# A change to a kernel

A Trainium2 kernel in Tile for eight cores. Each change is traced through the code before it is run; then its result is given, and at the end why.

## The inputs

From the reference program:

~~~python
kernel_name = 'mk_adaln_d1_jaxref_r4_969ac7'
_drawn_inputs = setup_float32
def setup_float32(seed: int=0):
    np.random.seed(seed)
    _w = jnp.asarray
    def _L0_attn_setup():
        import jax, jax.numpy as jnp
        import numpy as np
        HIDDEN = 512
        NUM_HEADS = 16
        HEAD_DIM = HIDDEN // NUM_HEADS
        RANK = 64
        BATCH = 1
        SEQ = 512
        key = jax.random.key(0)
        k1, k2, k3, k4, k5 = jax.random.split(key, 5)
        s_in = 0.02
        return {'hidden_states': jax.random.normal(k1, (BATCH, SEQ, HIDDEN), jnp.float32), 'Wq': jax.random.normal(k2, (RANK, HIDDEN), jnp.float32) * s_in, 'Wk': jax.random.normal(k3, (RANK, HIDDEN), jnp.float32) * s_in, 'Wv': jax.random.normal(k4, (HIDDEN, HIDDEN), jnp.float32) * s_in, 'Wo': jax.random.normal(k5, (HIDDEN, HIDDEN), jnp.float32) * s_in}
    _L0_attn_in = _L0_attn_setup()
    def _L0_ffn_setup():
        import math
        import jax, jax.numpy as jnp
        import numpy as np
        DIM = 512
        RANK = 8
        B, T = (4, 1024)
        def _orthogonal(key, n):
            a = jax.random.normal(key, (n, n), dtype=jnp.float32)
            q, r = jnp.linalg.qr(a)
            q = q * jnp.sign(jnp.diagonal(r))[None, :]
            return q
        key = jax.random.key(0)
        kx, kf = jax.random.split(key)
        x = jax.random.normal(kx, (B, T, DIM), dtype=jnp.float32)
        fkeys = jax.random.split(kf, RANK)
        factors = jnp.stack([_orthogonal(fkeys[r], DIM) * (r + 1) ** (-0.5) for r in range(RANK)])
        bias = jnp.zeros((DIM,), dtype=jnp.float32)
        return {'x': x, 'factors': factors, 'bias': bias}
    _L0_ffn_in = _L0_ffn_setup()
    _L0_c = _w((lambda *s: np.random.randn(*s).astype(np.float32) * 0.05)(4, 512))
    _L0_wmod = _w((lambda *s: np.random.randn(*s).astype(np.float32) * 0.05)(512, 6 * 512) * 512 ** (-0.5))
    _d = {'L0_attn_hidden_states': _L0_attn_in['hidden_states'], 'L0_attn_Wq': _L0_attn_in['Wq'], 'L0_attn_Wk': _L0_attn_in['Wk'], 'L0_attn_Wv': _L0_attn_in['Wv'], 'L0_attn_Wo': _L0_attn_in['Wo'], 'L0_ffn_factors': _L0_ffn_in['factors'], 'L0_ffn_bias': _L0_ffn_in['bias'], 'L0_c': _L0_c, 'L0_wmod': _L0_wmod}
    _x0 = _d['L0_attn_hidden_states']
    _d['L0_attn_hidden_states'] = jax.random.normal(jax.random.fold_in(jax.random.key(0), 1), (4, 1024, 512), dtype=_x0.dtype)
    del _x0
    return _d
def setup_float32(seed=0):
    import zlib
    import numpy as np
    out = dict(_drawn_inputs(seed))
    spreads = {'L0_ffn_bias': (0.0, 0.877)}
    factors = {'L0_attn_Wq': 7.96, 'L0_attn_Wk': 7.449, 'L0_attn_Wv': 7.243, 'L0_attn_Wo': 7.234}
    for name, (base, spread) in spreads.items():
        noise = np.random.default_rng([zlib.crc32(name.encode()), seed]).standard_normal(out[name].shape)
        drawn = base * np.exp(spread * noise) if base else spread * noise
        out[name] = jnp.asarray(drawn.astype(out[name].dtype))
    for name, factor in factors.items():
        out[name] = (out[name] * factor).astype(out[name].dtype)
    return out
def setup_inputs():
    return {k: jnp.asarray(v).astype(jnp.bfloat16) for k, v in setup_float32(0).items()}
~~~

## The kernel

This version passes the check below.

~~~python
from concourse import bass, mybir
from concourse.libnrt import (
    PhysicalAddress,
    get_dma_mask_from_physical,
    logical_to_physical_core_id,
)
from concourse.kernels.custom_comms.operand import DstId, remote_transfer
from concourse.masks import make_identity
F32 = mybir.dt.float32
BF16 = mybir.dt.bfloat16
F16 = mybir.dt.float16
ALU = mybir.AluOpType
ACTF = mybir.ActivationFunctionType
ET = mybir.EngineType
AX = mybir.AxisListType
P = 128
D = 512
EPS = 1e-5
MAX_SCALE = 64.0
def input_shard_spec():
    cores = ("core_a", "core_b", "hbm")
    return {
        "L0_attn_hidden_states": (("core_a", "core_b"), "hbm", None),
        "L0_attn_Wo": (("core_b", "hbm"), None),
        "L0_ffn_factors": (None, ("core_b", "hbm"), None),
        "L0_wmod": (None, cores),
    }
class Route:
    def __init__(self, arm):
        self.arm = arm
        self.rank = arm.logical % 8
        self.first = arm.logical - self.rank
    def phys(self, rank):
        return logical_to_physical_core_id(self.first + rank, self.arm.node_id_4)
    def mask(self, rank):
        return get_dma_mask_from_physical(self.arm.pa.phys, self.phys(rank))
    def mask_between(self, src, dst):
        return get_dma_mask_from_physical(self.phys(src), self.phys(dst))
    def dst(self, rank):
        pa = PhysicalAddress.from_phys(self.phys(rank))
        return DstId(rid=pa.rid, pnc=pa.pnc)
    def die_masks(self):
        first = self.rank - self.rank % 4
        taken, res = 0, {}
        for k in sorted(
            range(first, first + 4), key=lambda k: (bin(self.mask(k)).count("1"), k)
        ):
            free = self.mask(k) & ~taken
            mine = [e for e in range(16) if free >> e & 1][:4]
            assert len(mine) == 4
            res[k] = sum(1 << e for e in mine)
            taken |= res[k]
        return res
def arms(tc, engines):
    for arm in tc.SwitchCoreId(engines, n=256):
        yield Route(arm)
def kernel(tc, ins, outs):
    nc = tc.nc
    with (
        tc.sbuf_pool(name="const", bufs=1) as cp,
        tc.sbuf_pool(name="work", bufs=2) as wp,
        tc.psum_pool(name="ps", bufs=1) as pp,
        tc.manual_schedule(
            engines={ET.PE, ET.Activation, ET.DVE, ET.Pool, ET.SP}
        ),
    ):
        build(tc, nc, ins, outs[0], cp, wp, pp)
def build(tc, nc, ins, out, cp, wp, pp):
    def ps(tag, shape, dt, name):
        return pp.tile(shape, dt, name=name, tag=tag)
    def sb(shape, dt, name):
        return cp.tile(shape, dt, name=name)
    c_sb = sb([4, D], BF16, "c_sb")
    x_sb = sb([P, 4, D], BF16, "x_sb")
    wm_sb = sb([P, 4, 384], BF16, "wm_sb")
    wqk_sb = sb([P, D], BF16, "wqk_sb")
    wo_sb = sb([P, D], BF16, "wo_sb")
    wv_sb = sb([P, 4, D], BF16, "wv_sb")
    f_sb = sb([P, 8, D], BF16, "f_sb")
    bias_sb = sb([P, D], BF16, "bias_sb")
    x_in = ins["L0_attn_hidden_states"]
    nc.scalar.dma_start(out=c_sb[:], in_=ins["L0_c"][:, :])
    nc.sync.dma_start(out=x_sb[:, 0, :], in_=x_in[0, 0:P, :])
    nc.sync.dma_start(
        out=wm_sb[:], in_=ins["L0_wmod"][:, :].rearrange("(t p) c -> p t c", p=P)
    )
    for t in range(1, 4):
        nc.sync.dma_start(out=x_sb[:, t, :], in_=x_in[0, t * P : (t + 1) * P, :])
    nc.sync.dma_start(out=wqk_sb[0:64, :], in_=ins["L0_attn_Wq"][:, :])
    nc.sync.dma_start(out=wqk_sb[64:128, :], in_=ins["L0_attn_Wk"][:, :])
    nc.sync.dma_start(out=wo_sb[:], in_=ins["L0_attn_Wo"][:, :])
    for h in range(2):
        nc.sync.dma_start(
            out=wv_sb[:, :, h * 256 : (h + 1) * 256],
            in_=ins["L0_attn_Wv"][:, h * 256 : (h + 1) * 256].rearrange("(t p) d -> p t d", p=P),
        )
    id_b = sb([P, P], BF16, "id_b")
    id_h = sb([P, P], F16, "id_h")
    ones_row = sb([1, P], F16, "ones_row")
    ones_col = sb([P, 1], BF16, "ones_col")
    ones_sq = sb([P, P], BF16, "ones_sq")
    mhalf = sb([P, 4], F32, "mhalf")
    wake = sb([1, 1], F32, "wake")
    make_identity(nc, id_b[:])
    nc.vector.memset(wake[:], 0.0)
    nc.vector.memset(ones_row[:], 1.0)
    nc.vector.memset(ones_col[:], 1.0)
    nc.vector.memset(mhalf[:], -0.5)
    nc.vector.memset(ones_sq[:], 1.0)
    nc.scalar.activation(wake[:], wake[:], ACTF.Exp)
    nc.vector.tensor_copy(id_h[:], id_b[:])
    zeros = sb([P, D], BF16, "zeros")
    nc.vector.memset(zeros[:], 0.0)
    def spin(n):
        for _ in range(n):
            nc.tensor.matmul(idle_ps[:], lhsT=id_b[:], rhs=zeros[:], start=True, stop=True)
    def load_factors(lo, hi):
        nc.vector.memset(f_sb[0:1, lo:hi, 0:1], 0.0)
        for g in range(lo, hi, 2):
            nc.sync.dma_start(
                out=f_sb[:, g : g + 2, :],
                in_=ins["L0_ffn_factors"][g : g + 2, :, :].rearrange("r d e -> d r e"),
            )
    mrow = sb([1, 3072], F16, "mrow")
    grow = sb([1, 3072], BF16, "grow")
    wvo = sb([P, 4, 4, P], BF16, "wvo")
    fsum = sb([P, 4, D], BF16, "fsum")
    ka = [sb([65, D], F16, f"ka{h}") for h in range(2)]
    vp = [sb([P, 4, D], BF16, f"vp{h}") for h in range(2)]
    recv = sb([P, 8, 4, D], BF16, "recv")
    qa = sb([65, D], F16, "qa")
    for h in range(2):
        nc.vector.memset(ka[h][64:65, :], MAX_SCALE)
    idle_ps = ps("x", [P, D], F32, "idle_ps")
    shared = [mrow, grow, wvo, fsum, ka[1], vp[1], recv]
    with tc.collective(
        replica_groups=[list(range(8))], shared_outs=[s[:] for s in shared], sems=14
    ) as cc:
        s_mod, s_g, s_wvo, s_f, s_k = cc.sems[0:5]
        s_v = cc.sems[5:9]
        s_o = cc.sems[9:14]
        spin(3)
        ct_ps = ps("r", [P, 4, 4], BF16, "ct_ps")
        for t in range(4):
            nc.tensor.transpose(
                ct_ps[:, t, :], c_sb[:, t * P : (t + 1) * P], id_b[0:4, 0:4]
            )
        ce = sb([P, 4, 4], F32, "ce")
        sct = sb([P, 4, 4, 2], BF16, "sct")
        nc.scalar.activation(ce[:], ct_ps[:], ACTF.Exp, scale=-1.0)
        st = sb([P, 4, 6], F32, "st")
        ag = sb([P, 4, 2], F32, "ag")
        rstd = sb([P, 4], F32, "rstd")
        ve = sb([P, 4], F32, "ve")
        xn = sb([P, 4, D], F16, "xn")
        xt = sb([P, 4, D], F16, "xt")
        def stats(t):
            nc.vector.bn_stats(st[:, t, :], x_sb[:, t, :])
            nc.vector.bn_aggr(ag[:, t, :], st[:, t, :])
        def rsq(sl):
            nc.vector.tensor_scalar_add(ve[:, sl], ag[:, sl, 1], EPS)
            nc.gpsimd.tensor_tensor(
                out=rstd[:, sl], in0=ve[:, sl], in1=mhalf[:, sl], op=ALU.pow
            )
        def norm(t):
            nc.vector.tensor_scalar(
                out=xn[:, t, :], in0=x_sb[:, t, :], scalar1=ag[:, t, 0:1],
                scalar2=rstd[:, t : t + 1], op0=ALU.subtract, op1=ALU.mult,
            )
        def xpose(t, tag, eng):
            tp = ps(tag, [P, 4, P], F16, f"tp{t}")
            for dt in range(4):
                nc.tensor.transpose(tp[:, dt, :], xn[:, t, dt * P : (dt + 1) * P], id_h[:])
            o = xt[:, :, t * P : (t + 1) * P]
            if eng is nc.scalar:
                nc.scalar.copy(o, tp[:])
            else:
                nc.vector.tensor_copy(o, tp[:])
        stats(0)
        nc.vector.tensor_scalar_add(ce[:], ce[:], 1.0)
        nc.vector.reciprocal(ce[:], ce[:])
        for k in range(2):
            nc.vector.tensor_tensor(out=sct[:, :, :, k], in0=ct_ps[:], in1=ce[:], op=ALU.mult)
        spin(2)
        m_ps = ps("y", [8, 384], F32, "m_ps")
        for t in range(4):
            nc.tensor.matmul(
                m_ps[:], lhsT=sct[:, t, :, :].rearrange("p b k -> p (b k)"),
                rhs=wm_sb[:, t, :], start=t == 0, stop=t == 3,
            )
        spin(2)
        nc.vector.bn_stats(st[:, 1, :], x_sb[:, 1, :])
        nc.vector.bn_stats(st[:, 2, :], x_sb[:, 2, :])
        nc.vector.bn_aggr(ag[:, 1, :], st[:, 1, :])
        rsq(slice(0, 2))
        load_factors(0, 8)
        nc.vector.bn_stats(st[:, 3, :], x_sb[:, 3, :])
        nc.vector.bn_aggr(ag[:, 2, :], st[:, 2, :])
        mv = sb([8, 384], F16, "mv")
        mg = sb([8, 384], BF16, "mg")
        nc.scalar.copy(mv[:], m_ps[:])
        nc.scalar.copy(mg[:], m_ps[:])
        for src, dst, sem in ((mv, mrow, s_mod), (mg, grow, s_g)):
            inc = cc.remote_dma_broadcast_einops(
                dst[:], src[:], remote_sem=sem, rearrange="R S c -> S () (R c)"
            )
            cc.wait_inc(sem, inc, acquire=[dst[:]])
        nc.vector.bn_aggr(ag[:, 3, :], st[:, 3, :])
        rsq(slice(2, 4))
        wot = sb([P, 4, P], BF16, "wot")
        wot_ps = ps("s", [P, 4, P], BF16, "wot_ps")
        for ft in range(4):
            nc.tensor.transpose(wot_ps[:, ft, :], wo_sb[:, ft * P : (ft + 1) * P], id_b[:])
        nc.scalar.copy(wot[:], wot_ps[:])
        wqkt = sb([P, 4, P], BF16, "wqkt")
        wq_ps = ps("r", [P, 4, P], BF16, "wq_ps")
        for t in range(4):
            nc.tensor.transpose(wq_ps[:, t, :], wqk_sb[:, t * P : (t + 1) * P], id_b[:])
        nc.scalar.copy(wqkt[:], wq_ps[:])
        norm(0)
        norm(1)
        wvo_ps = ps("y", [P, 4, P], F32, "wvo_ps")
        def fuse(dts):
            for dt in dts:
                for ft in range(4):
                    nc.tensor.matmul(
                        wvo_ps[:, dt, :], lhsT=wv_sb[:, ft, dt * P : (dt + 1) * P],
                        rhs=wot[:, ft, :], start=ft == 0, stop=ft == 3,
                    )
        one = ones_row[0:1, 0:1]
        mc_ps = ps("r", [P, 6, 4], F32, "mc_ps")
        def columns(k, ch, row, unit):
            for t in range(4):
                o = ch * D + t * P
                nc.tensor.matmul(
                    mc_ps[:, k, t : t + 1], lhsT=row[0:1, o : o + P], rhs=unit,
                    start=True, stop=True,
                )
        fuse((0, 1))
        xpose(0, "t", nc.scalar)
        norm(2)
        norm(3)
        xpose(1, "o", nc.scalar)
        columns(0, 1, mrow, one)
        columns(1, 0, mrow, one)
        fuse((2, 3))
        mcol = sb([P, 4, 4], F32, "mcol")
        msh = sb([P, 4], F16, "msh")
        nc.vector.tensor_scalar_add(mcol[:, 0, :], mc_ps[:, 0, :], 1.0)
        nc.vector.tensor_copy(msh[:], mc_ps[:, 1, :])
        nc.vector.tensor_copy(mcol[:, 1, :], mc_ps[:, 1, :])
        wvo_my = sb([P, 4, P], BF16, "wvo_my")
        nc.scalar.copy(wvo_my[:], wvo_ps[:])
        def send(pairs):
            for rt in arms(tc, [ET.Pool]):
                for to, src, dst, sem in pairs:
                    if to == "die":
                        masks = rt.die_masks()
                    else:
                        masks = {rt.rank ^ 1: rt.mask(rt.rank ^ 1)}
                    cc.remote_dma_fused(
                        [
                            remote_transfer(
                                dst_ids=[rt.dst(k)], dma_engine_mask=masks[k],
                                remote_sem=sem.sem, src=src, dst=dst(rt),
                            )
                            for k in masks
                        ]
                    )
        send([("die", wvo_my[:], lambda rt: wvo[:, rt.rank % 4, :, :], s_wvo)])
        cc.wait_inc(s_wvo, 16, acquire=[wvo[:]])
        wqm = sb([P, 4, P], F16, "wqm")
        for t in range(4):
            nc.vector.tensor_scalar(
                out=wqm[:, t, :], in0=wqkt[:, t, :], scalar1=mcol[:, 0, t : t + 1],
                scalar2=None, op0=ALU.mult,
            )
        qb_ps = ps("s", [P, 1], F32, "qb_ps")
        for t in range(4):
            nc.tensor.matmul(
                qb_ps[:], lhsT=wqkt[:, t, :], rhs=msh[:, t : t + 1], start=t == 0, stop=t == 3
            )
        qb = sb([P, 1], F32, "qb")
        nc.vector.tensor_copy(qb[:], qb_ps[:])
        xpose(2, "x", nc.vector)
        xpose(3, "t", nc.scalar)
        gr = sb([P, 2, 4], F32, "gr")
        gs = sb([P, 2, 4], F32, "gs")
        gc = sb([P, 2, 4], F32, "gc")
        qk_ps = [ps(tag, [P, 256], F32, f"qk_ps{tag}") for tag in ("o", "y")]
        def queries(h):
            for dt in range(4):
                nc.tensor.matmul(
                    qk_ps[h][:], lhsT=wqm[:, dt, :], rhs=xt[:, dt, h * 256 : (h + 1) * 256],
                    start=dt == 0, stop=dt == 3,
                )
        queries(0)
        columns(2, 4, mrow, one)
        columns(3, 3, mrow, one)
        columns(4, 2, grow, ones_col[0:1, :])
        columns(5, 5, grow, ones_col[0:1, :])
        queries(1)
        ht = sb([P, 4, D], F16, "ht")
        def mod(dt):
            nc.vector.tensor_scalar(
                out=ht[:, dt, :], in0=xt[:, dt, :], scalar1=mcol[:, 0, dt : dt + 1],
                scalar2=mcol[:, 1, dt : dt + 1], op0=ALU.mult, op1=ALU.add,
            )
        g_bc = [sb([P, D], BF16, f"g_bc{k}") for k in range(2)]
        diag = [sb([P, 4, P], BF16, f"diag{k}") for k in range(2)]
        def diags(k, eng):
            for t in range(4):
                eng.tensor_scalar(
                    out=diag[k][:, t, :], in0=id_b[:], scalar1=gc[:, k, t : t + 1],
                    scalar2=None, op0=ALU.mult,
                )
        def spread(k):
            g_ps = ps("r", [P, 4, P], F32, f"g_ps{k}")
            nc.tensor.matmul(g_ps[:], lhsT=ones_sq[:], rhs=diag[k][:], start=True, stop=True)
            nc.scalar.copy(g_bc[k][:], g_ps[:].rearrange("p a b -> p (a b)"))
        def evac_act(dst, lo, h):
            nc.scalar.activation(
                dst[0:64, h * 256 : (h + 1) * 256], qk_ps[h][lo : lo + 64, :], ACTF.Identity,
                bias=qb[lo : lo + 64, :],
            )
        def evac_dve(dst, lo, h):
            nc.vector.tensor_scalar(
                out=dst[0:64, h * 256 : (h + 1) * 256], in0=qk_ps[h][lo : lo + 64, :],
                scalar1=qb[lo : lo + 64, :], scalar2=None, op0=ALU.add,
            )
        def mod_act(dt):
            nc.scalar.activation(
                ht[:, dt, :], xt[:, dt, :], ACTF.Identity, bias=mcol[:, 1, dt : dt + 1],
                scale=mcol[:, 0, dt : dt + 1],
            )
        evac_act(ka[0], 64, 0)
        mod(0)
        mod_act(3)
        nc.vector.tensor_copy(gr[:], mc_ps[:, 4:6, :])
        nc.vector.scalar_tensor_tensor(
            out=gc[:], in0=gr[:], scalar=-1.0, in1=gr[:], op0=ALU.mult, op1=ALU.max
        )
        nc.vector.tensor_scalar(
            out=gs[:], in0=gr[:], scalar1=0.0, scalar2=-0.5, op0=ALU.is_ge, op1=ALU.add
        )
        nc.vector.tensor_scalar(
            out=gc[:], in0=gc[:], scalar1=0.25, scalar2=2.0, op0=ALU.max, op1=ALU.mult
        )
        nc.vector.tensor_tensor(out=gc[:], in0=gc[:], in1=gs[:], op=ALU.mult)
        evac_dve(ka[0], 64, 1)
        send([("peer", ka[0][0:64, :], lambda rt: ka[1][0:64, :], s_k)])
        cc.wait_inc(s_k, 16, acquire=[ka[1][0:64, :]])
        nc.vector.memset(bias_sb[0:1, 0:1], 0.0)
        nc.sync.dma_start(
            out=bias_sb[:], in_=ins["L0_ffn_bias"][:].unsqueeze(0).to_broadcast([P, D])
        )
        mod(1)
        mod_act(2)
        diags(0, nc.vector)
        evac_act(qa, 0, 0)
        evac_act(qa, 0, 1)
        for k, add in ((2, 1.0), (3, 0.0)):
            nc.vector.tensor_scalar(
                out=mcol[:, k, :], in0=mc_ps[:, k, :], scalar1=add, scalar2=8.0 ** -0.5,
                op0=ALU.add, op1=ALU.mult,
            )
        diags(1, nc.gpsimd)
        cbsb = sb([P, 4, P], F16, "cbsb")
        def cb_rows():
            nc.gpsimd.tensor_scalar(
                out=cbsb[:, :, 0:64], in0=mcol[:, 2, :].unsqueeze(2).to_broadcast([P, 4, 64]),
                scalar1=1.0 / D, scalar2=None, op0=ALU.mult,
            )
            nc.gpsimd.tensor_copy(
                cbsb[:, :, 64:128], mcol[:, 3, :].unsqueeze(2).to_broadcast([P, 4, 64])
            )
        f4 = sb([P, 4, D], F16, "f4")
        f2 = sb([P, 2, D], F16, "f2")
        f_my = sb([P, D], BF16, "f_my")
        def add(out_ap, a, b):
            nc.vector.tensor_tensor(out=out_ap, in0=a, in1=b, op=ALU.add)
        v_t = {}
        def project(t):
            v_ps = v_t[t] = ps("txyx"[t], [P, 4, P], F32, f"v_ps{t}")
            for dt in range(4):
                nc.tensor.matmul(
                    v_ps[:], lhsT=ht[:, dt, t * P : (t + 1) * P], rhs=wvo[:, :, dt, :],
                    start=dt == 0, stop=dt == 3,
                )
        def values(t):
            if t not in v_t:
                project(t)
            nc.vector.tensor_tensor(
                out=vp[0][:, t, :], in0=v_t[t][:].rearrange("p a b -> p (a b)"), in1=g_bc[0][:],
                op=ALU.mult,
            )
        def send_values(ts):
            send(
                [
                    ("peer", vp[0][:, t, :], (lambda rt, t=t: vp[1][:, t, :]), s_v[t])
                    for t in ts
                ]
            )
            for t in ts:
                cc.wait_inc(s_v[t], 16, acquire=[vp[1][:, t, :]])
        s_t = {}
        nms, pts, o_t, r_t, x2s, x2bs, rs2s, h2s = {}, {}, {}, {}, {}, {}, {}, {}
        def scores(i):
            s_ps = ps("s", [P, 2, D], F32, f"s_ps{i}")
            for h in range(2):
                nc.tensor.matmul(
                    s_ps[:, h, :], lhsT=qa[0:64, i * P : (i + 1) * P], rhs=ka[h][0:64, :],
                    start=True, stop=True,
                )
            s_t[i] = s_ps
        def row_max(i):
            nm = nms[i] = wp.tile([P, 1], BF16, name="nm")
            nc.vector.tensor_reduce(
                out=nm[:], in_=s_t[i][:], axis=AX.XY, op=ALU.max, negate=True
            )
        def shift(i):
            row = s_t[i][0:1, 0, 0:P]
            nc.tensor.matmul(row, lhsT=nms[i][:], rhs=id_b[:], start=True, stop=True)
            nc.scalar.mul(qa[64:65, i * P : (i + 1) * P], row, 1.0 / MAX_SCALE)
        def probs(i):
            t_ps = ps("t", [P, 8, P], F32, f"t_ps{i}")
            for jt in range(8):
                nc.tensor.matmul(
                    t_ps[:, jt, :], lhsT=ka[jt // 4][:, (jt % 4) * P : (jt % 4 + 1) * P],
                    rhs=qa[:, i * P : (i + 1) * P], start=True, stop=True,
                )
            pt = wp.tile([P, 8, P], BF16, name="pt")
            nc.scalar.activation(pt[:], t_ps[:], ACTF.Exp)
            pts[i] = pt
        def attend(i, jts, cols=None):
            if i not in r_t:
                r_t[i] = ps("r", [P, 1], F32, f"r_ps{i}")[:]
            if (i, cols) not in o_t:
                o_t[i, cols] = ps("s" if cols == 0 else "o", [P, D], F32, f"o_ps{i}_{cols}")
            sl = slice(0, D) if cols is None else slice(cols * 256, cols * 256 + 256)
            for jt in jts:
                if cols != 1:
                    nc.tensor.matmul(
                        r_t[i], lhsT=pts[i][:, jt, :], rhs=ones_col[:],
                        start=jt == 0, stop=jt == 7,
                    )
                nc.tensor.matmul(
                    o_t[i, cols][:, sl], lhsT=pts[i][:, jt, :], rhs=vp[jt // 4][:, jt % 4, sl],
                    start=jt == 0, stop=jt == 7,
                )
        rinvs = {}
        def resid(i, cols=None):
            sl = slice(0, D) if cols is None else slice(cols * 256, cols * 256 + 256)
            if i not in x2s:
                rinvs[i] = wp.tile([P, 1], F32, name="rinv")
                nc.vector.reciprocal(rinvs[i][:], r_t[i])
                x2s[i] = wp.tile([P, D], F16, name="x2", bufs=3)
            nc.vector.scalar_tensor_tensor(
                out=x2s[i][:, sl], in0=o_t[i, cols][:, sl], scalar=rinvs[i][:],
                in1=x_sb[:, i, sl], op0=ALU.mult, op1=ALU.add,
            )
        st2s = {}
        def stats2(i, parts=1):
            if i not in st2s:
                st2s[i] = wp.tile([P, 2, 6], F32, name="st2")
            ag2 = wp.tile([P, 2], F32, name="ag2")
            ve2 = wp.tile([P, 1], F32, name="ve2")
            rs2 = wp.tile([P, 1], F32, name="rs2")
            if parts == 1:
                nc.vector.bn_stats(st2s[i][:, 0, :], x2s[i][:])
            else:
                nc.vector.bn_stats(st2s[i][:, 1, :], x2s[i][:, 256:512])
            nc.vector.bn_aggr(ag2[:], st2s[i][:, 0:parts, :])
            nc.vector.tensor_scalar_add(ve2[:], ag2[:, 1:2], EPS)
            nc.gpsimd.tensor_tensor(out=rs2[:], in0=ve2[:], in1=mhalf[:, 0:1], op=ALU.pow)
            rs2s[i] = rs2
        def rest(i, cols=slice(0, D)):
            if i not in x2bs:
                x2bs[i] = wp.tile([P, D], F32, name="x2b", bufs=3)
            nc.gpsimd.tensor_tensor(
                out=x2bs[i][:, cols], in0=x2s[i][:, cols], in1=b1_bc[:, cols], op=ALU.add
            )
        def turn(i, dts=range(4), tag="x"):
            t2 = ps(tag, [P, 4, P], F16, f"t2_{i}_{dts[0]}")
            if i not in h2s:
                h2s[i] = wp.tile([P, 4, P], F16, name="h2")
            lo, hi = dts[0], dts[-1] + 1
            for dt in dts:
                nc.tensor.transpose(t2[:, dt, :], x2s[i][:, dt * P : (dt + 1) * P], id_h[:])
            nc.scalar.copy(h2s[i][:, lo:hi, :], t2[:, lo:hi, :])
        outr = out[:, :, :].rearrange("b (h t p) d -> (b h) t p d", h=2, t=4)
        def mix(i, y, dts, cols=slice(0, D)):
            for dt in dts:
                nc.tensor.matmul(
                    y[:, cols], lhsT=h2s[i][:, dt, :], rhs=fc[:, dt, cols],
                    start=dt == 0, stop=dt == 3,
                )
        def finish(i, y, cols=slice(0, D)):
            nc.vector.scalar_tensor_tensor(
                out=recv[:, 0, i, cols], in0=y[:, cols], scalar=rs2s[i][:],
                in1=x2bs[i][:, cols], op0=ALU.mult, op1=ALU.add,
            )
        def gather(i, parts):
            for rt in arms(tc, [ET.Pool]):
                for cols, sem in parts if rt.rank else ():
                    cc.remote_dma_fused(
                        [
                            remote_transfer(
                                dst_ids=[rt.dst(0)], dma_engine_mask=rt.mask(0),
                                remote_sem=sem.sem, src=recv[:, 0, i, cols],
                                dst=recv[:, rt.rank, i, cols],
                            )
                        ]
                    )
        def store(pieces):
            for rt in arms(tc, [ET.Pool, ET.SP]):
                for i, cols, sem in () if rt.rank else pieces:
                    n = sum(bin(rt.mask_between(s, 0)).count("1") for s in range(1, 8))
                    cc.wait_inc(sem, n, acquire=[recv[:, 1:, i, cols]])
                    nc.sync.dma_start(
                        out=outr[:, i, :, cols].rearrange("r p d -> p r d"),
                        in_=recv[:, :, i, cols],
                    )
        def ffn(i):
            y = ps("y", [P, D], F32, f"y_ps{i}")
            mix(i, y, range(4))
            finish(i, y)
            gather(i, [(full, s_o[i])])
        full, left, right = slice(0, D), slice(0, 256), slice(256, D)
        fs = sb([P, 4, D], BF16, "fs")
        fc = sb([P, 4, D], BF16, "fc")
        cm = sb([P, D], BF16, "cm")
        bb = sb([P, D], F32, "bb")
        b1_bc = sb([P, D], F32, "b1_bc")
        def gain(t):
            if t < 2:
                nc.scalar.mul(fs[:, t, :], fsum[:, t, :], mcol[:, 2, t : t + 1])
            else:
                nc.vector.tensor_scalar(
                    out=fs[:, t, :], in0=fsum[:, t, :], scalar1=mcol[:, 2, t : t + 1],
                    scalar2=None, op0=ALU.mult,
                )
        project(0)
        spread(0)
        scores(0)
        for h in range(2):
            g = h * 4
            add(f4[:, h * 2 : h * 2 + 2, :], f_sb[:, g : g + 2, :], f_sb[:, g + 2 : g + 4, :])
        add(f2[:], f4[:, 0:2, :], f4[:, 2:4, :])
        add(f_my[:], f2[:, 0, :], f2[:, 1, :])
        send([("die", f_my[:], lambda rt: fsum[:, rt.rank % 4, :], s_f)])
        cc.wait_inc(s_f, 16, acquire=[fsum[:]])
        cb_rows()
        row_max(0)
        project(1)
        values(0)
        project(2)
        spread(1)
        shift(0)
        probs(0)
        values(1)
        send_values([0, 1])
        project(3)
        values(2)
        send_values([2])
        values(3)
        send_values([3])
        scores(1)
        row_max(1)
        attend(0, (0, 1, 2))
        shift(1)
        attend(0, (4, 5, 6))
        probs(1)
        for t in range(4):
            gain(t)
        attend(0, (3, 7))
        resid(0)
        scores(2)
        row_max(2)
        stats2(0)
        cm_ps = ps("y", [P, D], F32, "cm_ps")
        for t in range(4):
            nc.tensor.matmul(
                cm_ps[:], lhsT=cbsb[:, t, :], rhs=fsum[:, t, :], start=t == 0, stop=t == 3
            )
        nc.scalar.copy(cm[0:64, :], cm_ps[0:64, :])
        nc.scalar.copy(cm[64:128, :], cm_ps[0:64, :])
        turn(0)
        attend(1, range(0, 3))
        shift(2)
        nc.scalar.copy(bb[0:64, :], cm_ps[64:128, :])
        nc.scalar.copy(bb[64:128, :], cm_ps[64:128, :])
        nc.vector.tensor_tensor(
            out=fs[:], in0=fs[:], in1=cm[:].unsqueeze(1).to_broadcast([P, 4, D]),
            op=ALU.subtract,
        )
        attend(1, range(3, 6))
        probs(2)
        nc.vector.tensor_tensor(
            out=fc[:], in0=fs[:], in1=g_bc[1][:].unsqueeze(1).to_broadcast([P, 4, D]),
            op=ALU.mult,
        )
        nc.gpsimd.tensor_tensor(out=bb[:], in0=bb[:], in1=bias_sb[:], op=ALU.add)
        nc.gpsimd.tensor_tensor(out=b1_bc[:], in0=bb[:], in1=g_bc[1][:], op=ALU.mult)
        rest(0)
        attend(1, range(6, 8))
        resid(1)
        scores(3)
        row_max(3)
        ffn(0)
        stats2(1)
        rest(1)
        turn(1)
        attend(2, range(0, 3))
        shift(3)
        attend(2, range(3, 6))
        probs(3)
        attend(2, range(6, 8))
        resid(2)
        ffn(1)
        stats2(2)
        rest(2)
        store([(0, full, s_o[0])])
        turn(2)
        attend(3, range(8), 0)
        resid(3, 0)
        st2s[3] = wp.tile([P, 2, 6], F32, name="st2")
        nc.vector.bn_stats(st2s[3][:, 0, :], x2s[3][:, left])
        ffn(2)
        store([(1, full, s_o[1])])
        rest(3, left)
        attend(3, range(8), 1)
        turn(3, range(0, 2))
        resid(3, 1)
        rest(3, right)
        stats2(3, 2)
        y_l = ps("t", [P, 2, D], F32, "y_l")
        y_r = ps("s", [P, 2, D], F32, "y_r")
        mix(3, y_l[:, 0, :], range(0, 2), left)
        mix(3, y_r[:, 0, :], range(0, 2), right)
        turn(3, range(2, 4), "r")
        mix(3, y_l[:, 0, :], range(2, 4), left)
        mix(3, y_r[:, 0, :], range(2, 4), right)
        finish(3, y_l[:, 0, :], left)
        finish(3, y_r[:, 0, :], right)
        gather(3, [(left, s_o[3]), (right, s_o[4])])
        store([(2, full, s_o[2]), (3, left, s_o[3]), (3, right, s_o[4])])
~~~

## The check

Each version is built for the chip and then run in the instruction-level simulator with its race detector on. The run must end, and the outputs must be finite and agree with the reference within bounds. A version can fail by a data race, a semaphore race, a deadlock, NaN or inf, wrong values, a read of memory that it has not written, or a refusal by the build. The simulator fills memory that was never written with NaN and refuses most reads of bytes that still belong to an earlier tile. Tile gives a tile its slot at its first write; tiles of one tag take their slots in the order in which the code first writes them, while other ready work may be reordered; a deadlock over slots is found when the kernel is built.

## Change 1, to the kernel above

~~~diff
--- before.py
+++ after.py
@@ -129,16 +129,19 @@
     vp = [sb([P, 4, D], BF16, f"vp{h}") for h in range(2)]
     recv = sb([P, 8, 4, D], BF16, "recv")
     qa = sb([65, D], F16, "qa")
+    kb = sb([P, D], F16, "kb")
+    q2 = sb([P, D], F16, "q2")
     for h in range(2):
         nc.vector.memset(ka[h][64:65, :], MAX_SCALE)
     idle_ps = ps("x", [P, D], F32, "idle_ps")
-    shared = [mrow, grow, wvo, fsum, ka[1], vp[1], recv]
+    shared = [mrow, grow, wvo, fsum, ka[1], kb, vp[1], recv]
     with tc.collective(
-        replica_groups=[list(range(8))], shared_outs=[s[:] for s in shared], sems=14
+        replica_groups=[list(range(8))], shared_outs=[s[:] for s in shared], sems=16
     ) as cc:
         s_mod, s_g, s_wvo, s_f, s_k = cc.sems[0:5]
         s_v = cc.sems[5:9]
-        s_o = cc.sems[9:14]
+        s_o = cc.sems[9:15]
+        s_kb = cc.sems[15]
         spin(3)
         ct_ps = ps("r", [P, 4, 4], BF16, "ct_ps")
         for t in range(4):
@@ -318,9 +321,9 @@
             g_ps = ps("r", [P, 4, P], F32, f"g_ps{k}")
             nc.tensor.matmul(g_ps[:], lhsT=ones_sq[:], rhs=diag[k][:], start=True, stop=True)
             nc.scalar.copy(g_bc[k][:], g_ps[:].rearrange("p a b -> p (a b)"))
-        def evac_act(dst, lo, h):
+        def evac_act(dst, lo, h, to=0):
             nc.scalar.activation(
-                dst[0:64, h * 256 : (h + 1) * 256], qk_ps[h][lo : lo + 64, :], ACTF.Identity,
+                dst[to : to + 64, h * 256 : (h + 1) * 256], qk_ps[h][lo : lo + 64, :], ACTF.Identity,
                 bias=qb[lo : lo + 64, :],
             )
         def evac_dve(dst, lo, h):
@@ -348,8 +351,14 @@
         )
         nc.vector.tensor_tensor(out=gc[:], in0=gc[:], in1=gs[:], op=ALU.mult)
         evac_dve(ka[0], 64, 1)
-        send([("peer", ka[0][0:64, :], lambda rt: ka[1][0:64, :], s_k)])
+        send(
+            [
+                ("peer", ka[0][0:64, :], lambda rt: ka[1][0:64, :], s_k),
+                ("peer", ka[0][0:64, :], lambda rt: kb[64:128, :], s_kb),
+            ]
+        )
         cc.wait_inc(s_k, 16, acquire=[ka[1][0:64, :]])
+        cc.wait_inc(s_kb, 16, acquire=[kb[64:128, :]])
         nc.vector.memset(bias_sb[0:1, 0:1], 0.0)
         nc.sync.dma_start(
             out=bias_sb[:], in_=ins["L0_ffn_bias"][:].unsqueeze(0).to_broadcast([P, D])
@@ -359,6 +368,8 @@
         diags(0, nc.vector)
         evac_act(qa, 0, 0)
         evac_act(qa, 0, 1)
+        evac_act(q2, 0, 0, 64)
+        evac_act(q2, 0, 1, 64)
         for k, add in ((2, 1.0), (3, 0.0)):
             nc.vector.tensor_scalar(
                 out=mcol[:, k, :], in0=mc_ps[:, k, :], scalar1=add, scalar2=8.0 ** -0.5,
@@ -407,9 +418,11 @@
         nms, pts, o_t, r_t, x2s, x2bs, rs2s, h2s = {}, {}, {}, {}, {}, {}, {}, {}
         def scores(i):
             s_ps = ps("s", [P, 2, D], F32, f"s_ps{i}")
-            for h in range(2):
+            for h, (q, k, rows) in enumerate(
+                ((qa, ka[0], slice(0, 64)), (q2, kb, slice(64, 128)))
+            ):
                 nc.tensor.matmul(
-                    s_ps[:, h, :], lhsT=qa[0:64, i * P : (i + 1) * P], rhs=ka[h][0:64, :],
+                    s_ps[:, h, :], lhsT=q[rows, i * P : (i + 1) * P], rhs=k[rows, :],
                     start=True, stop=True,
                 )
             s_t[i] = s_ps
@@ -464,15 +477,15 @@
             if i not in st2s:
                 st2s[i] = wp.tile([P, 2, 6], F32, name="st2")
             ag2 = wp.tile([P, 2], F32, name="ag2")
-            ve2 = wp.tile([P, 1], F32, name="ve2")
             rs2 = wp.tile([P, 1], F32, name="rs2")
             if parts == 1:
                 nc.vector.bn_stats(st2s[i][:, 0, :], x2s[i][:])
             else:
                 nc.vector.bn_stats(st2s[i][:, 1, :], x2s[i][:, 256:512])
             nc.vector.bn_aggr(ag2[:], st2s[i][:, 0:parts, :])
-            nc.vector.tensor_scalar_add(ve2[:], ag2[:, 1:2], EPS)
-            nc.gpsimd.tensor_tensor(out=rs2[:], in0=ve2[:], in1=mhalf[:, 0:1], op=ALU.pow)
+            nc.gpsimd.tensor_scalar(
+                out=rs2[:], in0=ag2[:, 1:2], scalar1=EPS, scalar2=-0.5, op0=ALU.add, op1=ALU.pow
+            )
             rs2s[i] = rs2
         def rest(i, cols=slice(0, D)):
             if i not in x2bs:
@@ -617,23 +630,27 @@
         probs(3)
         attend(2, range(6, 8))
         resid(2)
+        rest(2)
         ffn(1)
         stats2(2)
-        rest(2)
         store([(0, full, s_o[0])])
         turn(2)
         attend(3, range(8), 0)
         resid(3, 0)
+        y_2 = ps("y", [P, D], F32, "y_2")
+        mix(2, y_2[:], range(4))
+        finish(2, y_2[:], left)
+        finish(2, y_2[:], right)
+        gather(2, [(left, s_o[2]), (right, s_o[5])])
         st2s[3] = wp.tile([P, 2, 6], F32, name="st2")
         nc.vector.bn_stats(st2s[3][:, 0, :], x2s[3][:, left])
-        ffn(2)
         store([(1, full, s_o[1])])
         rest(3, left)
         attend(3, range(8), 1)
         turn(3, range(0, 2))
         resid(3, 1)
+        stats2(3, 2)
         rest(3, right)
-        stats2(3, 2)
         y_l = ps("t", [P, 2, D], F32, "y_l")
         y_r = ps("s", [P, 2, D], F32, "y_r")
         mix(3, y_l[:, 0, :], range(0, 2), left)
@@ -644,4 +661,6 @@
         finish(3, y_l[:, 0, :], left)
         finish(3, y_r[:, 0, :], right)
         gather(3, [(left, s_o[3]), (right, s_o[4])])
-        store([(2, full, s_o[2]), (3, left, s_o[3]), (3, right, s_o[4])])
+        store(
+            [(2, left, s_o[2]), (2, right, s_o[5]), (3, left, s_o[3]), (3, right, s_o[4])]
+        )
~~~

### Trace

1. The hunks in order.
- New tiles `kb` and `q2`, each [128, 512] F16 (1 KiB per partition). `kb` joins `shared`; `sems` goes 14 to 16; `s_o = cc.sems[9:15]`; `s_kb = cc.sems[15]`.
- `evac_act` gains `to`, the first destination partition.
- The key send gains a second pair into `kb[64:128, :]` on `s_kb`, with its own wait.
- Two ACT evacuations write `q2[64:128]` from `qk_ps` (tags "o" and "y").
- `scores` takes its second half from `q2` and `kb`, rows 64 to 127.
- `stats2` drops `ve2` and computes rs2 in one Pool `tensor_scalar`.
- `rest(2)` moves before `ffn(1)`. `ffn(2)` becomes an explicit mix, two finishes and a two-part gather, placed before the left `bn_stats` of block 3.
- `stats2(3, 2)` moves before `rest(3, right)`, and the last store has four pieces.

2. Semaphore indices. `cc.sems[9:15]` holds indices 9 to 14, so `s_o[5]` is 14. `s_kb` is 15, the last of 16. `s_v` keeps 5 to 8. No index is shared.

3. Key exchange. `send` takes masks `{rank ^ 1: rt.mask(rank ^ 1)}` for both pairs. Does `s_kb` reach 16? The first pair uses the same mask and waits for 16, and `s_v[t]` also gets one peer transfer each against 16. `store` counts a transfer's increments as the mask's set bits, so equal masks give equal counts: 16 on `s_k` and 16 on `s_kb`. Each semaphore has one transfer, so increments from another transfer cannot fill the wait. The Trainium skill's DMA page warns about exactly such sharing, and it is absent here.

4. Bytes of `kb`. The source `ka[0][0:64, :]` is [64, 512] and so is the destination. The source is written by `evac_act(ka[0], 64, 0)` for columns 0 to 255 and `evac_dve(ka[0], 64, 1)` for 256 to 511, both before the send, and is never rewritten. Readers of `kb` use only `slice(64, 128)`, exactly what `acquire=[kb[64:128, :]]` covers. Rows 0 to 63 stay unwritten; does anything read them? `probs` reads `ka[jt // 4]`, not `kb`, so no. No local instruction writes `kb`, so an early arrival from the peer destroys nothing.

5. `q2`. `evac_act(q2, 0, 0, 64)` reads `qk_ps[0][0:64, :]` with bias `qb[0:64, :]` and writes `q2[64:128, 0:256]`; the second call fills columns 256 to 511. Input and bias both start at partition 0, with 64 channels; the output starts at 64. A shift of 64 partitions between input and output, in the other direction, is already made by `evac_act(ka[0], 64, 0)`. ACT may read PSUM and write SBUF.
Does the later read of `qk_ps` endanger its slot? The next "y" writer is `project(2)` and the next "o" writer is `attend(0)`, both later in the code. They wait for ACT reads that need only `qk_ps` and `qb`, so the wait ends.

6. `scores`. For i=0 the first matmul contracts partitions 0 to 63 of `qa` and `ka[0]`, the second 64 to 127 of `q2` and `kb`. In each matmul both operands start on the same partition. Could the two row tiles collide in PSUM? Each can run beside the other, and the PSUM page warns that different row tiles must not write one bank together. Here `s_ps[:, 0, :]` is 512 fp32, one full bank, and `s_ps[:, 1, :]` is the next bank. They do not share.
What about `shift(i)`, a 128-row matmul into bank 0 of the same tile? It reads `nms[i]`, which `row_max(i)` produces by reading both halves, so both score matmuls have completed. The next "s" tenant follows those readers too. For i=1, 2 and 3 the column slices reach 512, inside `q2`.
The values match the previous ones: `q2` holds the same queries and `kb` the same peer keys.

7. `stats2`. Pool reads `ag2[:, 1:2]` from SBUF and writes `rs2` in F32, with no PSUM operand. Arithmetic: (var + EPS) to the power -0.5, as before. Is the instruction legal? Pool already runs `tensor_scalar` in `cb_rows` and `ALU.pow` in `rsq`; the Trainium skill does not say whether pow may be the second op with immediates. Nothing printed forbids it, so a small doubt stays.
Slots: `ag2` has two, so block 2's `bn_aggr` on DVE waits for Pool's block 0 read, and block 3's for block 1's. Both are earlier on Pool. `rs2` for block 2 replaces block 0's after `finish(0)`; block 3's replaces block 1's after `finish(1)`. Both finishes precede.

8. `rest(2)` earlier. It reads `x2s[2]`, completed by `resid(2)` on the line above, and `b1_bc`, written before `rest(0)`. `x2b` has three slots, so block 2 takes the third without waiting. `rest(3, left)` reuses block 0's slot after `finish(0)`.

9. Block 2's FFN. `y_2` takes tag "y" after `y_ps1`, whose reader `finish(1)` is earlier on DVE. `mix(2, y_2[:], range(4))` reads `h2s[2]` from `turn(2)`, with `start` at dt=0 and `stop` at dt=3 over one full bank. `finish` left and right read all 512 columns between them, `rs2s[2]` from `stats2(2)` and `x2bs[2]`.
Could DVE, now waiting in finish(2) before `bn_stats` of block 3, close a cycle? PE's mix needs ACT's copy in `turn(2)` and DVE's earlier `finish(1)`. PE's preceding `attend(3, range(8), 0)` needs `pts[3]` and the "s" and "r" slots, all released by earlier work. Pool's rs2(2) stands before `store([(0, ...)])`. No edge points to a later DVE instruction.

10. Gather and store. Left goes on `s_o[2]`, right on `s_o[5]`, one transfer per sender on each. The last store waits for n on each with the same columns: 0 to 255 and 256 to 511. Rank 0's Pool waits in `store` for the other ranks; after the value exchange rank 0 sends nothing for which they could wait, since `parts if rt.rank` and `() if rt.rank` separate the roles. Moving `gather(2)` before `store(1)` therefore adds no cycle.

11. Block 3 tail. `stats2(3, 2)` needs `x2s[3]` right from `resid(3, 1)` and the left `bn_stats`; both stand earlier. The swap with `rest(3, right)` only reorders two Pool instructions without dependence between them, and `finish` waits for both.

12. Weighing. No count, slot or order fails. The riskiest access is the PE read of `kb[64:128]` beside the other row tile; `cc.wait_inc(s_kb, 16, acquire=[kb[64:128, :]])` and the separate bank of `s_ps[:, 1, :]` close it. The remaining doubt is the build's view of the Pool add-then-pow. The forecast is a pass.

Verdict before the run: it passes the check (chance of passing: 88 in 100).

### Result

The version was refused by the build.

~~~text
AssertionError: tensor_scalar on nc.gpsimd: op0=add and op1=pow must each be one of bypass, add, subtract, mult, max, min, is_equal, is_gt, is_ge, is_le, is_lt, the Pool engine's TENSOR_SCALAR op set (neuron-cc: NCC_IXCG966 "Instruction engine check failed (Pool)"; a bit-vector op pair is a Vector-engine-only form there, NCC_IBIR766). not_equal and the bit-vector ops run on nc.vector.tensor_scalar; divide, pow, mod and abs_max on neither engine's tensor_scalar
~~~

## Trying a fix

The message refuses a `tensor_scalar` on `nc.gpsimd` with `op0=add` and `op1=pow`: Pool's set for that instruction has add but not pow, and pow is on neither engine's `tensor_scalar`. The one such call is the line in `stats2` where change 1 folded `ve2` and the power into `rs2`. Step 7 doubted that pairing but took `ALU.pow` in `rsq` as support, which is a `tensor_tensor`. `cb_rows` and `diags` use only mult, so no other place slips. A repair has to apply pow through `tensor_tensor` with `mhalf`. Moving the pair to `nc.vector.tensor_scalar` would be refused too. The add is legal on Pool, so it stays there and DVE keeps the instruction fewer that the change gave it; only the fusion goes.

~~~diff
--- before.py
+++ after.py
@@ -484,7 +484,9 @@
                 nc.vector.bn_stats(st2s[i][:, 1, :], x2s[i][:, 256:512])
             nc.vector.bn_aggr(ag2[:], st2s[i][:, 0:parts, :])
+            ve2 = wp.tile([P, 1], F32, name="ve2")
             nc.gpsimd.tensor_scalar(
-                out=rs2[:], in0=ag2[:, 1:2], scalar1=EPS, scalar2=-0.5, op0=ALU.add, op1=ALU.pow
-            )
+                out=ve2[:], in0=ag2[:, 1:2], scalar1=EPS, scalar2=None, op0=ALU.add
+            )
+            nc.gpsimd.tensor_tensor(out=rs2[:], in0=ve2[:], in1=mhalf[:, 0:1], op=ALU.pow)
             rs2s[i] = rs2
         def rest(i, cols=slice(0, D)):
~~~

Both Pool forms now have precedents: `cb_rows` passes one op with `scalar2=None`, and the original `stats2` used this `tensor_tensor` pow. `ve2` is written and read on Pool over the same partitions, with Tile ordering the pair; its two slots free in Pool order and cost few bytes. The refusal came before any run, so the `kb` row tile, 16 semaphores and the split of block 2 are untested. Their counts and slots trace clean, which leaves a moderate risk. Chance of passing: 86 in 100.

The patched version passed the check.

The run confirms that the builder accepts the add as a Pool `tensor_scalar` and the power as a Pool `tensor_tensor`, and that the rest of change 1 passes with them; the patched version was not run on a chip. The patch cures the fault for the check. It gives up only the fusion into one Pool instruction, and the addition stays off DVE. The hunks passed together, so none is proven alone. "A repair has to apply pow through `tensor_tensor`" was too strong: the ScalarE page of the Trainium skill gives another way to the same power, VectorE's reciprocal followed by a `Sqrt` activation.

## Why change 1 failed

The rule comes from the builder's message: an op is legal only within the op set of its own instruction on its own engine. Before the change these lines were safe because `nc.vector.tensor_scalar_add` did the addition, and the power was a separate `tensor_tensor` whose exponent came from a tile instead of an immediate.

On a chip. The build refuses this version, so no program exists and nothing reaches a chip.

The trace in hindsight. Step 7 went wrong in its weighing. It reached the exact line and then said "Pool already runs `tensor_scalar` in `cb_rows` and `ALU.pow` in `rsq`", "Nothing printed forbids it, so a small doubt stays." That joins an instruction from one place with an op from another and takes the pair as probably legal.

The kernel before the change gave the warning: `mhalf` is a tile filled with -0.5 solely to be the exponent of a `tensor_tensor`. A constant tile in place of an immediate suggests that the scalar form was not available, though only the builder's op list proves it.

Step 10 is also false where it says "Rank 0's Pool waits in `store`": `cc.wait_inc` executes nothing by default. The count is waited for by later accesses to the acquired `recv` slices, here the SP `dma_start`. Its phrase "Moving `gather(2)` before `store(1)`" is false as well: `ffn(2)`, which held that gather, already stood before `store([(1, full, s_o[1])])`, so the change moved the gather only ahead of block 3's left `bn_stats`. The conclusion that no cycle arises is unaffected, and the patched version passed with that order.

To carry over. When an edit fuses instructions, or moves an op to another instruction or engine, check each op against the op set of the new instruction on its engine. `pow` in a Pool `tensor_tensor` does not make it legal in `tensor_scalar`.
